# Sharing the PSUM evacuation of the next block's transposed, normalised rows between ScalarE and VectorE in the attention step loop

A Trainium2 kernel in raw Bass, reviewed for correctness before it was run.

## The reference

~~~python
import numpy as np
import jax
import jax.numpy as jnp
def _softmax(x, axis=-1):
    return jax.nn.softmax(x, axis=axis)
def _gelu(x):
    return jax.nn.gelu(x, approximate=True)
def _silu(x):
    return jax.nn.silu(x)
def _sigmoid(x):
    return jax.nn.sigmoid(x)
def _layernorm(x, axis=-1, eps=1e-05):
    m = jnp.mean(x, axis=axis, keepdims=True)
    v = jnp.var(x, axis=axis, keepdims=True)
    return (x - m) / jnp.sqrt(v + eps)
def _scatter_add(tgt, idx, src, axis=0):
    return tgt.at[idx].add(src)
def _segment_sum(src, seg, n):
    return jax.ops.segment_sum(src, seg, n)
kernel_name = 'mk_xattn_ffn_d1_seqx_r4_061e3f'
def setup_inputs(seed: int=0):
    np.random.seed(seed)
    _w = jnp.asarray
    def _rec_inputs():
        import jax
        import jax.numpy as jnp
        _rk = jax.random.key(seed)
        x = -0.0003929 + 0.9999 * jax.random.normal(jax.random.fold_in(_rk, 1), (16, 100, 512), jnp.float32)
        _lenS = 100 - jax.random.randint(jax.random.fold_in(_rk, 7), (16,), 0, max(1, 100 // 4) + 1, jnp.int32)
        _lenS2 = 361 - jax.random.randint(jax.random.fold_in(_rk, 8), (16,), 0, max(1, 361 // 4) + 1, jnp.int32)
        _ctx_2048P = jax.random.normal(jax.random.fold_in(_rk, 11), (16, 16, 512), jnp.float32)
        _ctx_2048c = jax.random.dirichlet(jax.random.fold_in(_rk, 511), 0.3 * jnp.ones((16,), jnp.float32), (16, 361))
        _ctx_2048t = jnp.einsum('bsk,bkd->bsd', _ctx_2048c, _ctx_2048P)
        _ctx_2048t = _ctx_2048t * jax.lax.rsqrt(jnp.mean(jnp.square(_ctx_2048t)) + 1e-12) * 0.953939
        ctx_2048 = -1.39393e-06 + 0.999914 * (_ctx_2048t + 0.3 * jax.random.normal(jax.random.fold_in(_rk, 611), (16, 361, 512), jnp.float32))
        itok_BxS_0_1023 = jax.random.randint(jax.random.fold_in(_rk, 12), (16, 100), 0, 256, jnp.int32)
        return (x, ctx_2048, itok_BxS_0_1023)
    x, ctx_2048, itok_BxS_0_1023 = _rec_inputs()
    def _L0_xattn_setup():
        import jax, jax.numpy as jnp
        import numpy as np
        B, Lq, Lk = (2, 1024, 256)
        Q_DIM, KV_DIM = (512, 512)
        H, HD = (16, 128)
        KVC, QC, R = (128, 192, 64)
        LOOKBACK = 8
        NEG = -1e+30
        def _rope(x, L):
            half = x.shape[-1] // 2
            inv_freq = 1.0 / 10000.0 ** (jnp.arange(half, dtype=jnp.float32) / half)
            ang = jnp.arange(L, dtype=jnp.float32)[:, None] * inv_freq
            cos, sin = (jnp.cos(ang), jnp.sin(ang))
            x1, x2 = (x[..., :half], x[..., half:])
            return jnp.concatenate([x1 * cos - x2 * sin, x1 * sin + x2 * cos], axis=-1)
        key = jax.random.key(seed)
        ks = jax.random.split(key, 11)
        def w(k, shape, fan_in):
            return jax.random.normal(k, shape, jnp.float32) / np.sqrt(fan_in).astype(np.float32)
        return {'q': jax.random.normal(ks[0], (B, Lq, Q_DIM), jnp.float32), 'kv': jax.random.normal(ks[1], (B, Lk, KV_DIM), jnp.float32), 'seg_id': jnp.sort(jax.random.randint(ks[2], (B, Lq), 0, Lk), axis=-1), 'W_kvc': w(ks[3], (KV_DIM, KVC), KV_DIM), 'W_dq': w(ks[4], (Q_DIM, QC), Q_DIM), 'W_uq': w(ks[5], (QC, H * HD), QC), 'W_qr': w(ks[6], (QC, H * R), QC), 'W_uk': w(ks[7], (KVC, H * HD), KVC), 'W_kr': w(ks[8], (KVC, R), KVC), 'W_uv': w(ks[9], (KVC, H * HD), KVC), 'W_o': w(ks[10], (H * HD, Q_DIM), H * HD)}
    _L0_xattn_all = _L0_xattn_setup()
    _L0_xattn_in = {k: v for k, v in _L0_xattn_all.items() if k in ('W_kvc', 'W_dq', 'W_uq', 'W_qr', 'W_uk', 'W_kr', 'W_uv', 'W_o')}
    del _L0_xattn_all
    def _L0_ffn_setup():
        import jax, jax.numpy as jnp
        import numpy as np
        HIDDEN = 512
        INTER = 1408
        B, S = (2, 512)
        def _ternary(key, shape):
            return jax.random.randint(key, shape, -1, 2).astype(jnp.float32)
        key = jax.random.key(seed)
        ks = jax.random.split(key, 7)
        x = jax.random.normal(ks[0], (B, S, HIDDEN), dtype=jnp.float32)
        gate_w = _ternary(ks[1], (INTER, HIDDEN))
        up_w = _ternary(ks[2], (INTER, HIDDEN))
        down_w = _ternary(ks[3], (HIDDEN, INTER))
        gate_s = jax.random.uniform(ks[4], (INTER,), minval=0.01, maxval=0.1, dtype=jnp.float32)
        up_s = jax.random.uniform(ks[5], (INTER,), minval=0.01, maxval=0.1, dtype=jnp.float32)
        down_s = jax.random.uniform(ks[6], (HIDDEN,), minval=0.01, maxval=0.1, dtype=jnp.float32)
        return {'x': x, 'gate_w': gate_w, 'up_w': up_w, 'down_w': down_w, 'gate_s': gate_s, 'up_s': up_s, 'down_s': down_s}
    _L0_ffn_all = _L0_ffn_setup()
    _L0_ffn_in = {k: v for k, v in _L0_ffn_all.items() if k in ('gate_w', 'up_w', 'down_w', 'gate_s', 'up_s', 'down_s')}
    del _L0_ffn_all
    return {'x': x, 'ctx_2048': ctx_2048, 'itok_BxS_0_1023': itok_BxS_0_1023, 'L0_xattn_W_kvc': _L0_xattn_in['W_kvc'], 'L0_xattn_W_dq': _L0_xattn_in['W_dq'], 'L0_xattn_W_uq': _L0_xattn_in['W_uq'], 'L0_xattn_W_qr': _L0_xattn_in['W_qr'], 'L0_xattn_W_uk': _L0_xattn_in['W_uk'], 'L0_xattn_W_kr': _L0_xattn_in['W_kr'], 'L0_xattn_W_uv': _L0_xattn_in['W_uv'], 'L0_xattn_W_o': _L0_xattn_in['W_o'], 'L0_ffn_gate_w': _L0_ffn_in['gate_w'], 'L0_ffn_up_w': _L0_ffn_in['up_w'], 'L0_ffn_down_w': _L0_ffn_in['down_w'], 'L0_ffn_gate_s': _L0_ffn_in['gate_s'], 'L0_ffn_up_s': _L0_ffn_in['up_s'], 'L0_ffn_down_s': _L0_ffn_in['down_s']}
def reference(x, ctx_2048, itok_BxS_0_1023, L0_xattn_W_kvc, L0_xattn_W_dq, L0_xattn_W_uq, L0_xattn_W_qr, L0_xattn_W_uk, L0_xattn_W_kr, L0_xattn_W_uv, L0_xattn_W_o, L0_ffn_gate_w, L0_ffn_up_w, L0_ffn_down_w, L0_ffn_gate_s, L0_ffn_up_s, L0_ffn_down_s):
    import jax
    import jax.numpy as jnp
    def _L0_xattn_ref(q, kv, seg_id, W_kvc, W_dq, W_uq, W_qr, W_uk, W_kr, W_uv, W_o):
        import jax, jax.numpy as jnp
        import numpy as np
        B, Lq, Lk = (2, 1024, 256)
        Q_DIM, KV_DIM = (512, 512)
        H, HD = (16, 128)
        KVC, QC, R = (128, 192, 64)
        LOOKBACK = 8
        NEG = -1e+30
        def _rope(x, L):
            half = x.shape[-1] // 2
            inv_freq = 1.0 / 10000.0 ** (jnp.arange(half, dtype=jnp.float32) / half)
            ang = jnp.arange(L, dtype=jnp.float32)[:, None] * inv_freq
            cos, sin = (jnp.cos(ang), jnp.sin(ang))
            x1, x2 = (x[..., :half], x[..., half:])
            return jnp.concatenate([x1 * cos - x2 * sin, x1 * sin + x2 * cos], axis=-1)
        b, lq, _ = q.shape
        lk = kv.shape[1]
        kv_c = kv @ W_kvc
        q_c = q @ W_dq
        q_nope = (q_c @ W_uq).reshape(b, lq, H, HD).transpose(0, 2, 1, 3)
        q_rope = (q_c @ W_qr).reshape(b, lq, H, R).transpose(0, 2, 1, 3)
        k_nope = (kv_c @ W_uk).reshape(b, lk, H, HD)
        v = (kv_c @ W_uv).reshape(b, lk, H, HD)
        k_rope = kv_c @ W_kr
        q_rope = _rope(q_rope, lq)
        k_rope = _rope(k_rope, lk)
        scale = 1.0 / np.sqrt(HD + R).astype(np.float32)
        scores = (jnp.einsum('bhqd,bkhd->bhqk', q_nope, k_nope) + jnp.einsum('bhqr,bkr->bhqk', q_rope, k_rope)) * scale
        k_ids = jnp.arange(lk)[None, None, :]
        qs = seg_id[:, :, None]
        good = (k_ids <= qs) & (k_ids >= qs - LOOKBACK)
        scores = jnp.where(good[:, None, :, :], scores, NEG)
        attn = jax.nn.softmax(scores, axis=-1)
        out = jnp.einsum('bhqk,bkhd->bqhd', attn, v).reshape(b, lq, H * HD)
        return out @ W_o
    def _L0_ffn_ref(x, gate_w, up_w, down_w, gate_s, up_s, down_s):
        import jax, jax.numpy as jnp
        import numpy as np
        HIDDEN = 512
        INTER = 1408
        B, S = (2, 512)
        def _ternary(key, shape):
            return jax.random.randint(key, shape, -1, 2).astype(jnp.float32)
        b, s, h = x.shape
        xf = x.reshape(b * s, h)
        g = jnp.einsum('th,ih->ti', xf, gate_w) * gate_s
        u = jnp.einsum('th,ih->ti', xf, up_w) * up_s
        hdn = jax.nn.silu(g) * u
        out = jnp.einsum('ti,hi->th', hdn, down_w) * down_s
        return out.reshape(b, s, -1)
    x = x + _L0_xattn_ref(_layernorm(x, axis=-1), ctx_2048, itok_BxS_0_1023, L0_xattn_W_kvc, L0_xattn_W_dq, L0_xattn_W_uq, L0_xattn_W_qr, L0_xattn_W_uk, L0_xattn_W_kr, L0_xattn_W_uv, L0_xattn_W_o)
    x = x + _L0_ffn_ref(_layernorm(x, axis=-1), L0_ffn_gate_w, L0_ffn_up_w, L0_ffn_down_w, L0_ffn_gate_s, L0_ffn_up_s, L0_ffn_down_s)
    return x
_drawn_inputs = setup_inputs
def setup_inputs(seed=0):
    import zlib
    import numpy as np
    out = dict(_drawn_inputs(seed))
    spreads = {}
    factors = {}
    for name, (base, spread) in spreads.items():
        noise = np.random.default_rng([zlib.crc32(name.encode()), seed]).standard_normal(out[name].shape)
        drawn = base * np.exp(spread * noise) if base else spread * noise
        out[name] = jnp.asarray(drawn.astype(out[name].dtype))
    for name, factor in factors.items():
        out[name] = (out[name] * factor).astype(out[name].dtype)
    return out
~~~

## The kernel before

This version passed the check below.

Parts that the change does not touch are left out, as marked.

~~~python
from contextlib import ExitStack
import numpy as np
import concourse.bass as bass
from concourse import mybir
F32 = mybir.dt.float32
F32R = mybir.dt.float32r
I32 = mybir.dt.int32
U16 = mybir.dt.uint16
BF16 = mybir.dt.bfloat16
ALU = mybir.AluOpType
ACT = mybir.ActivationFunctionType
AX = mybir.AxisListType
P = 128
NB, LQ, LK, D = 16, 100, 361, 512
H, HD, R = 16, 128, 64
KVC, QC = 128, 192
LOOKBACK = 8
WIN = LOOKBACK + 1
NEG = -1e30
SCALE = 1.0 / float((HD + R) ** 0.5)
EPS = 1e-5
INTER = 1408
KC = D // P
TOK = NB * LQ
GQ = 7
GK = GQ * WIN
HALF = P // 2
GR = P
GROUPS = 3
GSTART = (0, 13, 26)
STEP = 40
STEPS = 8
TB = STEP * STEPS
BLOCKS = TOK // TB
BG = STEPS * GROUPS
ALLG = BLOCKS * BG
PERIOD = 5
HH = H // 2
SR = GQ * HH
SK = 2 * SR
LT = 80
NLT = TB // LT
ROW = KVC + R
KT = 3
TROWS = KT * P
SLOTS = STEPS
FAR = -2.0 ** 127
SPOTS = 2 * (GQ + 1)
MEANS = WIN
FIRST_ROW = LOOKBACK
FIRST_SEQS = (TB + LQ - 1) // LQ
WTOK = 2 * GQ * GROUPS
WSTEPS = 3
WROWS = WSTEPS * WTOK
WSETS = (STEPS + WSTEPS - 1) // WSTEPS
IC = INTER // P
WR = 2 * KC * P + D
FRONT = 7
EARLY = 3
POOL_PARTS = (3, 5, 7, 9)
DVE_PARTS = tuple(c for c in range(IC) if c not in POOL_PARTS)
RING = 4
AHEAD = 3
# ... lines 64 to 68 left out
def build(nc, a):
    with ExitStack() as whole:
        def sb(name, shape, dt=F32, stack=whole):
            return stack.enter_context(nc.sbuf_tensor(name, shape, dt))
        def sem(name):
            return whole.enter_context(nc.semaphore(name))
        table = nc.dram_tensor("kv_table", [FIRST_ROW + NB * TROWS, ROW], F32, kind="Internal").ap()
        x1 = nc.dram_tensor("x1_rows", [TOK, D], F32, kind="Internal").ap()
        ps = whole.enter_context(nc.psum_tensor("ps", [P, 8, 512], F32))
        ident = sb("ident", [P, P])
        rows = sb("rows", [LT, NLT, D])
        with ExitStack() as plain:
            rowsT32 = sb("rowsT32", [P, KC, TB], F32, plain)
# ... lines 82 to 85 left out
        ln_f = NormStage("lnf", sb, sem, rows, rowsT, four, ps, ident)
        sums = [sb(f"residual{i}", [LT, D]) for i in range(2)]
        scale = sb("ffn_scale", [P, 2 * IC + KC])
        low_mass = sb("low_mass", [P, IC])
# ... lines 90 to 125 left out
class Fetch:
# ... lines 127 to 130 left out
    def start(self, pool, table, k, idx):
# ... lines 132 to 135 left out
        ).then_inc(self.landed[k], 16)
def compress(pe, b, m, w, rowsT, ps, ln, qc_mm):
    pe.wait_ge(ln.hi_ok, Count(NLT)(b, NLT))
    for c in range(KC):
        last = pe.matmul(ps[:, m, 0:TB], w["wdq"][:, c, m * P:(m + 1) * P], rowsT[:, c, :],
# ... lines 141 to 147 left out
def build_setup(nc, block, sem, a, w, ps, ident, table, rows, rowsT, four, ln, qc_mm, fetch):
    with ExitStack() as ctx:
        def sb(name, shape, dt=F32, stack=ctx):
            return stack.enter_context(nc.sbuf_tensor(name, shape, dt))
        RAWS = 4
        UQ, UK, UV, QR, WO = 0, 2 * P, 3 * P, 4 * P, 5 * P
        HW = WO + D
# ... lines 155 to 207 left out
        def _(sp):
# ... lines 209 to 226 left out
            load_ctx(3, 3)
            sp.dma_start(rows[:, :, :], a["x"][0:TB, :].rearrange("(t p) d -> p t d", p=LT)).then_inc(x_in, 16)
            with sp.Fori(0, NB // 4 - 1) as q:
                for i in range(4):
# ... lines 231 to 241 left out
        def _(pool):
# ... lines 243 to 271 left out
            for n in range(NB):
# ... lines 273 to 283 left out
                if n == 7:
                    ln.root(pool, 0)
        @block.scalar
        def _(act):
# ... lines 288 to 330 left out
            for t in range(NLT):
                ln.high(act, 0, t, (0, 1))
        @block.vector
        def _(dve):
# ... lines 335 to 339 left out
            def key_mask_piece(k):
                if k == 0:
                    link(dve.tensor_copy(wanted[:, :], segm[:, :]))
                elif k == 1:
                    link(dve.tensor_scalar(wanted[:, :], wanted[:, :], edge_of[:, 0:1], None, ALU.add))
                elif k == 2:
                    link(dve.tensor_scalar(inside[:, :], wanted[:, :], 0.0, float(LK - 1), ALU.max, ALU.min))
                elif k == 3:
                    link(dve.tensor_tensor(inside[:, :], inside[:, :], wanted[:, :], ALU.not_equal))
                else:
                    dve.tensor_scalar(w["edge"][:, :, :].rearrange("p s x -> p (s x)"), inside[:, :],
                                      edge_of[:, 1:2], None, ALU.mult).then_inc(edge_ok, 1)
# ... lines 352 to 392 left out
            def turn(n, q, i):
# ... lines 394 to 398 left out
                if n == 1:
                    index_work()
                elif 4 <= n < NLT + 7:
                    ln.piece(dve, 0, n - 4, x_in)
                elif NLT + 7 <= n:
                    key_mask_piece(n - NLT - 7)
            for n in range(NB):
# ... lines 406 to 408 left out
        def _(pe):
# ... lines 410 to 431 left out
                        pe.matmul(ps[:, b + t, 0:ROW], lo[i][:, c, t * P:(t + 1) * P],
                                  wkv[:, c, 0:ROW], start=False, stop=False, skip_group_check=True)
                    last = high(t, KC - 1)
                last.then_inc(mm, 1)
                hd = hw[i % 2]
                pe.wait_ge(hw_in[i % 2], 16 * (2 * q + i // 2 + 1))
                if later or n >= 1:
                    pe.wait_ge(l_lo, 2 * n)
                    pe.wait_ge(v_lo, 1 * n)
                for k in range(2):
                    last = pe.matmul(ps[:, 6, k * P:(k + 1) * P], hd[:, UQ + k * P:UQ + (k + 1) * P],
                                     hd[:, UK:UK + P], start=True, stop=True)
                last.then_inc(l_mm, 1)
                pe.matmul(ps[:, 7, :], hd[:, UV:UV + P], hd[:, WO:HW], start=True, stop=True).then_inc(v_mm, 1)
            turns(pe, turn)
            pe.wait_ge(tab_sum, NB - 1)
            pe.wait_ge(const_in, 80)
            for t in range(NLT):
                ln.turn(pe, 0, t, (0, 1))
            for m in range(2):
                compress(pe, 0, m, w, rowsT, ps, ln, qc_mm)
    return Setup(mm, v_mm, l_lo, v_lo, r_lo, tab_sum, tab_done, front_in, const_in, edge_ok)
class NormStage:
    def __init__(self, tag, sb, sem, rows, t_hi, t_lo, ps, ident):
        self.rows, self.t_hi, self.t_lo, self.ps, self.ident = rows, t_hi, t_lo, ps, ident
        self.st = sb(f"{tag}_st", [LT, NLT, 6])
        self.mv = sb(f"{tag}_mv", [LT, NLT, 2])
        self.var = sb(f"{tag}_var", [LT, NLT])
        self.rstd = sb(f"{tag}_rstd", [LT, NLT])
        self.power = sb(f"{tag}_power", [LT, NLT])
        self.stats_ok, self.power_ok, self.aggr_ok, self.var_ok, self.rstd_ok, self.norm_ok, self.turned, \
            self.hi_ok, self.lo_ok = (
                sem(f"{tag}_{s}") for s in ("stats", "power", "aggr", "var", "rstd", "norm", "turned", "hi", "lo"))
        self.read = self.hi_ok if t_lo is None else self.lo_ok
        self.c4, self.c1 = Count(NLT), Count(1)
    def stats(self, dve, b, t):
        dve.bn_stats(self.st[:, t, :], self.rows[:, t, :]).then_inc(self.stats_ok, 1)
    def variance(self, dve, b):
        dve.wait_ge(self.stats_ok, self.c4(b, NLT))
        dve.memset(self.power[:, :], -0.5).then_inc(self.power_ok, 1)
        for t in range(NLT):
            dve.bn_aggr(self.mv[:, t, :], self.st[:, t, :]).then_inc(self.aggr_ok, 1)
        dve.wait_ge(self.aggr_ok, self.c4(b, NLT))
        dve.tensor_scalar(self.var[:, :], self.mv[:, :, 1], EPS, None, ALU.add).then_inc(self.var_ok, 1)
    def root(self, pool, b):
        pool.wait_ge(self.power_ok, self.c1(b, 1))
        pool.wait_ge(self.var_ok, self.c1(b, 1))
        pool.tensor_tensor(self.rstd[:, :], self.var[:, :], self.power[:, :], ALU.pow).then_inc(self.rstd_ok, 1)
    def normalise(self, dve, b, t):
        dve.wait_ge(self.rstd_ok, self.c1(b, 1))
        dve.tensor_scalar(self.rows[:, t, :], self.rows[:, t, :], self.mv[:, t, 0:1],
                          self.rstd[:, t:t + 1], ALU.subtract, ALU.mult).then_inc(self.norm_ok, 1)
    def turn(self, pe, b, t, banks):
        pe.wait_ge(self.norm_ok, self.c4(b, t + 1))
        if t >= 2:
            pe.wait_ge(self.read, self.c4(b, t - 1))
        for c in range(KC):
            last = pe.transpose(self.ps[:, banks[t % 2], c * LT:(c + 1) * LT],
                                self.rows[:, t, c * P:(c + 1) * P], self.ident[0:LT, 0:LT])
        last.then_inc(self.turned, 1)
    def _bank(self, t, banks):
        return self.ps[:, banks[t % 2], 0:KC * LT].rearrange("p (c t) -> p c t", c=KC)
    def high(self, act, b, t, banks):
        act.wait_ge(self.turned, self.c4(b, t + 1))
        act.activation(self.t_hi[:, :, t * LT:(t + 1) * LT], self._bank(t, banks), ACT.Copy).then_inc(self.hi_ok, 1)
    def low(self, dve, b, t, banks):
        dve.wait_ge(self.hi_ok, self.c4(b, t + 1))
        cols = slice(t * LT, (t + 1) * LT)
        dve.tensor_tensor(self.t_lo[:, :, cols], self._bank(t, banks), self.t_hi[:, :, cols].bitcast(F32),
                          ALU.subtract).then_inc(self.lo_ok, 1)
    def piece(self, dve, b, n, x_in, loads=1):
        if n == 0:
            dve.wait_ge(x_in, 16 * loads)
        if n < NLT:
            self.stats(dve, b, n)
        elif n == NLT:
            self.variance(dve, b)
        else:
            for t in range(2):
                self.normalise(dve, b, 2 * (n - NLT - 1) + t)
def blocks_of(eng, body):
    body(0, True, False)
    with eng.Fori(1, BLOCKS - 1) as b:
        body(b, False, False)
    body(BLOCKS - 1, False, True)
def unrolled(eng, body):
    for b in range(BLOCKS):
        body(b, b == 0, b == BLOCKS - 1)
def ffn_high(ffn, c):
    return ffn["hi_front"][:, c, :] if c < FRONT else ffn["hi_back"][:, c - FRONT, :]
class Residual:
    def __init__(self, tag, sem, rows, src, dst):
        self.src, self.dst, self.rows = src, dst, rows
        self.loaded = [sem(f"{tag}_in{i}") for i in range(2)]
        self.summed = sem(f"{tag}_sum")
        self.stored = [sem(f"{tag}_out{i}") for i in range(2)]
    def _tile(self, ap, b, t):
        return ap[bass.ds(b * TB + t * LT, LT), :]
    def load(self, sp, b, t, fresh=False):
        i = t % 2
        if not fresh:
            sp.wait_ge(self.stored[i], b * 32 + 16 * (t // 2))
        sp.dma_start(self.rows[i][:, :], self._tile(self.src, b, t)).then_inc(self.loaded[i], 16)
    def store(self, sp, b, t):
        sp.wait_ge(self.summed, Count(NLT)(b, t + 1))
        sp.dma_start(self._tile(self.dst, b, t), self.rows[t % 2][:, :]).then_inc(self.stored[t % 2], 16)
    def start(self, sp, b, fresh=False):
        self.load(sp, b, 0, fresh)
        self.load(sp, b, 1, fresh)
    def rest(self, sp, b):
        for t in range(0, NLT, 2):
            self.store(sp, b, t)
            self.store(sp, b, t + 1)
            if t + 2 < NLT:
                self.load(sp, b, t + 2)
                self.load(sp, b, t + 3)
    def add(self, dve, b, t, done, bank):
        i = t % 2
        dve.wait_ge(self.loaded[i], b * 32 + 16 * (t // 2) + 16)
        dve.wait_ge(done, Count(NLT)(b, t + 1))
        dve.tensor_tensor(self.rows[i][:, :], bank, self.rows[i][:, :], ALU.add).then_inc(self.summed, 1)
    def finish(self, sp):
        for s in self.stored:
            sp.wait_ge(s, 32 * BLOCKS)
def build_attention(nc, block, ctx, a, w, ffn, ps, ident, table, x1, rows, rowsT, four, low_mass, ln, ln_f,
                    sums, qc_mm, fetch, setup):
    def sb(name, shape, dt=F32, stack=ctx):
        return stack.enter_context(nc.sbuf_tensor(name, shape, dt))
    def sem(name):
        return ctx.enter_context(nc.semaphore(name))
    E = 2 * GROUPS
# ... lines 563 to 583 left out
    ctx.enter_context(nc.sbuf_tensor("shared_space", [P, 2 * E * GK + 2 * GROUPS * SK + 32], F32))
# ... lines 585 to 609 left out
    oh_ok, ol_ok, oh_mm, o_mm, oT_act, oT_dve, bt_mm = (
        sem(s) for s in ("oh_ok", "ol_ok", "oh_mm", "o_mm", "oT_act", "oT_dve", "bt_mm"))
    c1, c2, c4, c8, c16, c12, c24 = (Count(n) for n in (1, 2, NLT, STEPS, 16, 12, 24))
    def gathered(b):
        return 16 * 2 * GROUPS * (b + 1)
    def rows_in(b):
        return 16 * (b + 1)
    q_out = [("lat", h) for h in range(H)] + [("rope", h) for h in range(HH)]
    def tiles_at(s):
        return {STEPS - 3: (0, 1), STEPS - 2: (2, 3)}.get(s, ())
    def key_bank(s):
        return 4 if s == 1 else 2
    def q_bank(o):
        return o % 4 if o < 20 else o - 16
    def q_dst(o):
        kind, h = q_out[o]
        return q_lat[:, h % 2, :, h // 2] if kind == "lat" else q_rope[:, :, h]
    def side_tokens(s, side):
        gap = GSTART[1] - GSTART[0]
# ... lines 629 to 632 left out
    def turn_back(pe, b):
        pe.wait_ge(oT_act, c2(b, 2))
        pe.wait_ge(oT_dve, c2(b, 2))
        for t in range(NLT):
            for c in range(KC):
                last = pe.transpose(ps[0:LT, 4 + t, c * P:(c + 1) * P], oT[:, c, t * LT:(t + 1) * LT],
                                    ident[:, :])
            last.then_inc(bt_mm, 1)
    def add_back(dve, b, t):
        res.add(dve, b, t, bt_mm, ps[0:LT, 4 + t, :])
    def split_high(act, c):
        act.wait_ge(ffn_in[c], 16)
# ... lines 645 to 662 left out
    def _(sp):
        def body(b, first, last):
            if first:
# ... lines 666 to 673 left out
                for s in range(WSTEPS):
                    spread(0, s, True)
            sp.wait_ge(ln.turned, c4(b, NLT))
            if not last:
                sp.dma_start(rows[:, :, :], a["x"][bass.ds((b + 1) * TB, TB), :]
                             .rearrange("(t p) d -> p t d", p=LT)).then_inc(x_in, 16)
            else:
                for s in res.stored:
                    sp.wait_ge(s, 32)
                sp.dma_start(rows[:, :, :], x1[0:TB, :].rearrange("(t p) d -> p t d", p=LT)
                             ).then_inc(ffn_x_in, 16)
            if not first:
# ... lines 686 to 708 left out
    def _(pool):
# ... lines 710 to 745 left out
        def body(b, first, last):
            if first:
# ... lines 748 to 758 left out
                for s in range(2, STEPS):
                    rotate(0, s, True)
            else:
                for s in range(2):
                    rotate(b, s, False)
# ... lines 764 to 766 left out
            if not last:
# ... lines 768 to 770 left out
                gather(b + 1, 1)
                ln.root(pool, b + 1)
                gather(b + 1, 2)
        unrolled(pool, body)
# ... lines 775 to 782 left out
    def _(pe):
        def query(b, o):
            kind, h = q_out[o]
            if 4 <= o < 20:
                pe.wait_ge(q_dve if o % 2 else q_act, c12(b, (o - 4) // 2 + 1))
            if kind == "lat":
                v, hs = "wl", slice(h, h + 1)
            else:
                v, hs = "wr", slice(2 * h, 2 * h + 2)
            parts = ((f"{v}_hi", qc_hi), (f"{v}_hi", qc_lo), (f"{v}_lo", qc_hi),
# ... lines 793 to 797 left out
        def turn_keys(b, s):
            pe.wait_ge(rot_ok, c8(b, s + 1))
            if s >= 2:
                pe.wait_ge(t_ev, c8(b, 1 if s == 2 else s))
                pe.wait_ge(tr_ev, c8(b, 1 if s == 2 else s))
            for g in range(GROUPS):
                last = pe.transpose(ps[:, key_bank(s) + 1, g * GR:(g + 1) * GR],
# ... lines 805 to 864 left out
        def body(b, first, last_block):
# ... lines 866 to 875 left out
            for o in range(4, len(q_out)):
                if o >= 20 and not first:
                    pe.wait_ge(res.summed, c4(b - 1, o - 19))
                if o == 22:
                    pe.wait_ge(q_act, c12(b, 10))
# ... lines 881 to 894 left out
            for s in range(STEPS):
# ... lines 896 to 905 left out
                if s + AHEAD + 1 < STEPS:
                    turn_keys(b, s + AHEAD + 1)
                for t in tiles_at(s):
                    if last_block:
                        ln_f.turn(pe, 0, t, (2, 3))
                    else:
                        ln.turn(pe, b + 1, t, (2, 3))
            if not last_block:
                pe.wait_ge(s_red, c16(b, 16))
                compress(pe, b + 1, 0, w, rowsT, ps, ln, qc_mm)
                compress(pe, b + 1, 1, w, rowsT, ps, ln, qc_mm)
            for h in range(H):
                pe.wait_ge(oh_ok, c16(b, h + 1))
# ... lines 919 to 931 left out
    def _(act):
# ... lines 933 to 935 left out
                act.activation(dst[:, :], ps[:, m, 0:TB], ACT.Copy).then_inc(qc_hi_ok, 1)
        def take_rope_keys(b, s):
            act.wait_ge(tr_mm, c8(b, s + 1))
            if s >= 2:
                act.wait_ge(s_mm, c16(b, 2 * s - 2))
            act.activation(ktr[s % 2][:, :], ps[:, key_bank(s) + 1, 0:GROUPS * GR], ACT.Copy).then_inc(tr_ev, 1)
        def take_latent_keys(b, s):
            act.wait_ge(t_mm, c8(b, s + 1))
            act.activation(ktn[s % 2][:, :], ps[:, key_bank(s), 0:GROUPS * GR], ACT.Copy).then_inc(t_ev, 1)
        def exps(b, s):
            act.wait_ge(s_sub, c8(b, s + 1))
            act.activation(ex[s % 2][:, :, :], sd[s % 2][:, :, :], ACT.Exp, scale=SCALE).then_inc(s_exp, 1)
        def take_probs(b, s):
            act.wait_ge(p_mm, c8(b, s + 1))
            for side in range(2):
                act.activation(pt[s % 2][side * HALF:side * HALF + GK, :], ps[0:GK, 4 + side, 0:GROUPS * SK],
                               ACT.Copy).then_inc(p_ev, 1)
        def take_values(b, s):
            act.wait_ge(av_mm, c8(b, s + 1))
            for side in range(2):
                if side:
                    act.wait_ge(lat_ev, c16(b, 2 * s + 1))
                act.activation(
                    side_tokens(s, side), ps[:, 6 + side, 0:GROUPS * SK].rearrange("p (g e r) -> p g e r", g=GROUPS, e=2),
                    ACT.Copy).then_inc(lat_ev, 1)
        def high_latent(b, h):
            if h >= RING:
                act.wait_ge(oh_mm, c16(b, h - RING + 1))
                act.wait_ge(ol_ok, c16(b, h - RING + 1))
            act.activation(o_hi[h % RING], q_lat[:, h % 2, :, h // 2], ACT.Copy).then_inc(oh_ok, 1)
        def body(b, first, last):
            if first:
                split_compressed(b)
                act.wait_ge(setup.tab_done, NB)
                act.wait_ge(setup.front_in, 16)
                act.wait_ge(setup.r_lo, 2 * NB)
            for o in range(0, len(q_out), 2):
                if o == 22:
                    take_rope_keys(b, 0)
                    take_latent_keys(b, 0)
                act.wait_ge(q_mm, c24(b, o + 1))
                act.activation(q_dst(o), ps[:, q_bank(o), 0:TB], ACT.Copy).then_inc(q_act, 1)
            take_rope_keys(b, 1)
            take_latent_keys(b, 1)
            for s in range(2, AHEAD + 1):
                take_rope_keys(b, s)
                exps(b, s - 2)
                take_latent_keys(b, s)
            take_probs(b, 0)
            for s in range(STEPS):
                if s and s + AHEAD < STEPS:
                    take_rope_keys(b, s + AHEAD)
                if s + AHEAD - 1 < STEPS:
                    exps(b, s + AHEAD - 1)
                if s and s + AHEAD < STEPS:
                    take_latent_keys(b, s + AHEAD)
                if s:
                    take_values(b, s)
                if s + 1 < STEPS:
                    take_probs(b, s + 1)
                if s == 0:
                    take_values(b, s)
                for t in tiles_at(s):
                    if last:
                        ln_f.high(act, 0, t, (2, 3))
                    else:
                        ln.high(act, b + 1, t, (2, 3))
            act.wait_ge(lat_ev, c16(b, 16))
            for h in range(RING):
                high_latent(b, h)
            if not last:
                split_compressed(b + 1)
            for h in range(RING, H):
                high_latent(b, h)
                if last and h % 3 == 0:
                    sum_halves(act, POOL_PARTS[(h - 6) // 3])
                if last and h % 3 == 2 and h >= 8:
                    split_high(act, (h - 8) // 3)
            act.wait_ge(o_mm, c16(b, H))
            for m in (0, 2):
                act.activation(oT[:, m, :], ps[:, 4 + m, 0:TB], ACT.Copy).then_inc(oT_act, 1)
        unrolled(act, body)
    @block.vector
    def _(dve):
        def split_compressed(b):
            for m, (hi, lo) in enumerate(((qc_hi, qc_lo), (q2_hi, q2_lo))):
                dve.wait_ge(qc_hi_ok, c2(b, m + 1))
                dve.tensor_tensor(lo[:, :], ps[:, m, 0:TB], hi[:, :].bitcast(F32),
                                  ALU.subtract).then_inc(qc_lo_ok, 1)
        def window(b, s):
            for e in range(2):
                dve.wait_ge(s_mm, c16(b, 2 * s + e + 1))
                dve.tensor_reduce(sc[:, e * GROUPS:(e + 1) * GROUPS, :],
                                  ps[:, e, 0:GROUPS * GK].rearrange("p (g q j) -> p g j q", g=GROUPS, q=GQ),
                                  AX.X, ALU.max).then_inc(s_red, 1)
            dve.wait_ge(s_red, c16(b, 2 * s + 2))
            dve.tensor_reduce(mx[:, :], sc[:, :, :], AX.X, ALU.max).then_inc(s_max, 1)
            dve.wait_ge(s_max, c8(b, s + 1))
            dve.tensor_tensor(sd[s % 2][:, :, :], sc[:, :, :],
                              mx[:, :].unsqueeze(2).to_broadcast([P, E, WIN]),
                              ALU.subtract).then_inc(s_sub, 1)
        def probs(b, s):
            dve.wait_ge(s_exp, c8(b, s + 1))
            dve.tensor_reduce(tot[:, :], ex[s % 2][:, :, :], AX.X, ALU.add).then_inc(s_sum, 1)
            dve.wait_ge(s_sum, c8(b, s + 1))
            dve.reciprocal(inv[:, :], tot[:, :]).then_inc(s_inv, 1)
            dve.wait_ge(s_inv, c8(b, s + 1))
            dve.tensor_tensor(pn[:, :, :], ex[s % 2][:, :, :],
                              inv[:, :].unsqueeze(2).to_broadcast([P, E, WIN]),
                              ALU.mult).then_inc(s_pn, 1)
            dve.wait_ge(s_pn, c8(b, s + 1))
            if s >= 2:
                dve.wait_ge(p_mm, c8(b, s - 1))
            dve.tensor_tensor(
                pf[s % 2][:, :, :].rearrange("p x (q j) -> p x q j", q=GQ),
                pn[:, :, :].unsqueeze(2).to_broadcast([P, E, GQ, WIN]),
                w["mask"][:, :].rearrange("p (q j) -> p q j", q=GQ).unsqueeze(1)
                .to_broadcast([P, E, GQ, WIN]), ALU.mult).then_inc(pf_ok, 1)
        def low_latent(b, h):
            dve.wait_ge(oh_ok, c16(b, h + 1))
            if h >= RING:
                dve.wait_ge(o_mm, c16(b, h - RING + 1))
            dve.tensor_tensor(o_lo[h % RING], q_lat[:, h % 2, :, h // 2], o_hi[h % RING].bitcast(F32),
                              ALU.subtract).then_inc(ol_ok, 1)
        adds, stats = (5, 7, 13, 17), (3, 9, 15, 21)
        def next_norm(b, last, piece):
            if last:
                ln_f.piece(dve, 0, piece, ffn_x_in)
            else:
                ln.piece(dve, b + 1, piece, x_in, loads=b + 1)
        def body(b, first, last):
            if first:
                split_compressed(b)
                dve.wait_ge(setup.const_in, 80)
                dve.wait_ge(setup.tab_done, NB)
                dve.wait_ge(setup.front_in, 16)
            for o in range(1, len(q_out), 2):
                dve.wait_ge(q_mm, c24(b, o + 1))
                dve.tensor_copy(q_dst(o), ps[:, q_bank(o), 0:TB]).then_inc(q_dve, 1)
                if o in adds and not first:
                    add_back(dve, b - 1, adds.index(o))
                if o in stats:
                    next_norm(b, last, stats.index(o))
            for s in range(AHEAD - 1):
                window(b, s)
                probs(b, s)
            for s in range(STEPS):
                if s + AHEAD - 1 < STEPS:
                    window(b, s + AHEAD - 1)
                    probs(b, s + AHEAD - 1)
                if NLT <= s + 1 < NLT + 3:
                    next_norm(b, last, s + 1)
                if last:
                    for t in tiles_at(s):
                        ln_f.low(dve, 0, t, (2, 3))
            for h in range(RING):
                low_latent(b, h)
            if not last:
                split_compressed(b + 1)
            for h in range(RING, H):
                low_latent(b, h)
                if last and h % 2 == 1 and (h - RING) // 2 < len(DVE_PARTS):
                    join_bits(dve, DVE_PARTS[(h - RING) // 2], bits_dve)
            if last:
                for c in DVE_PARTS[(H - RING) // 2:]:
                    join_bits(dve, c, bits_dve)
            dve.wait_ge(o_mm, c16(b, H))
            for m in (1, 3):
                dve.tensor_copy(oT[:, m, :], ps[:, 4 + m, 0:TB]).then_inc(oT_dve, 1)
        unrolled(dve, body)
    return (res, turn_back, add_back, ffn_x_in, split_high, split_low, whi_ok, wlo_pool, wlo_dve, bits_act, bits_dve)
def build_ffn(nc, block, ctx, a, ffn, ps, ident, x1, rows, rowsT, four, ln, sums, scale, attention,
              low_mass, low_any, low_flag):
    def sem(name):
        return ctx.enter_context(nc.semaphore(name))
    w_lo, h_hi, h_lo, act_g, hf, oT = (ffn[s] for s in ("lo", "h_hi", "h_lo", "silu", "hidden", "yT"))
    xT_hi, xT_lo = rowsT, four
    (attn_res, attn_turn_back, attn_add_back, x_in, split_high, split_low, whi_ok, wlo_pool, wlo_dve, bits_act,
     bits_dve) = attention
    s_in, tail_in, tail_out = sem("scale_in"), sem("tail_in"), sem("tail_out")
    any_step, any_mm, flag_ok = (sem(s) for s in ("any_step", "any_mm", "flag_ok"))
    res = Residual("fres", sem, sums, x1, a["out"])
    g_mm, u_mm, silu_ok, hf_ok, hh_ok, hl_ok, d_mm, d_act, d_dve, y_mm = (
        sem(s) for s in ("g_mm", "u_mm", "silu_ok", "hf_ok", "hh_ok", "hl_ok", "d_mm", "d_act", "d_dve", "y_mm"))
    cI, c4, c2 = Count(IC), Count(NLT), Count(2)
    @block.sync
    def _(sp):
        def body(b, first, last):
            if not last:
                sp.wait_ge(ln.turned, c4(b, NLT))
                sp.dma_start(rows[:, :, :], x1[bass.ds((b + 1) * TB, TB), :]
                             .rearrange("(t p) d -> p t d", p=LT)).then_inc(x_in, 16)
            if first:
                attn_res.rest(sp, BLOCKS - 1)
                attn_res.finish(sp)
            else:
                res.rest(sp, b - 1)
            res.start(sp, b, fresh=first)
        sp.dma_start(scale[:, :], a["ffn_scale"]).then_inc(s_in, 16)
        for s in attn_res.stored:
            sp.wait_ge(s, 64)
        blocks_of(sp, body)
        tail = x1[bass.ds((BLOCKS - 1) * TB, TB), :], a["out"][bass.ds((BLOCKS - 1) * TB, TB), :]
        sp.wait_ge(ln.turned, NLT * BLOCKS)
        for t in range(2, NLT):
            sp.dma_start(rows[:, t, :], tail[0][t * LT:(t + 1) * LT, :]).then_inc(tail_in, 16)
        for t in range(2):
            res.store(sp, BLOCKS - 1, t)
        for t in range(2, NLT):
            sp.wait_ge(res.summed, NLT * (BLOCKS - 1) + t + 1)
            sp.dma_start(tail[1][t * LT:(t + 1) * LT, :], rows[:, t, :]).then_inc(tail_out, 16)
        for s in res.stored:
            sp.wait_ge(s, 32 * (BLOCKS - 1) + 16)
        sp.wait_ge(tail_out, 16 * (NLT - 2))
    @block.gpsimd
    def _(pool):
        with pool.Fori(1, BLOCKS) as b:
            ln.root(pool, b)
    def wt(part, c, which, k):
        cols = slice(which * KC * P + k * P, which * KC * P + (k + 1) * P)
        return ffn_high(ffn, c)[:, cols] if part == "hi" else w_lo[:, c, cols]
    @block.tensor
    def _(pe):
        def turn_back(b, t):
# ... lines 1160 to 1162 left out
            if t >= 2:
                pe.wait_ge(res.summed, c4(b, t - 1))
            for k in range(KC):
                last = pe.transpose(ps[0:LT, 6 + t % 2, k * P:(k + 1) * P],
                                    oT[:, k, t * LT:(t + 1) * LT], ident[:, :])
            last.then_inc(y_mm, 1)
        def flag_product():
# ... lines 1170 to 1174 left out
        def low_part_made(c):
            if c in POOL_PARTS:
                pe.wait_ge(wlo_pool, POOL_PARTS.index(c) + 1)
            else:
                pe.wait_ge(wlo_dve, DVE_PARTS.index(c) + 1)
        def body(b, first, last_block, some_low):
            pe.wait_ge(ln.lo_ok, c4(b, NLT))
            for c in range(IC):
                if first:
# ... lines 1184 to 1193 left out
                for which in range(2):
                    if c >= 2:
                        pe.wait_ge(hf_ok if which else silu_ok, cI(b, c - 1))
                    for k in range(KC):
                        product(which, "hi", xT_lo, k, start=(k == 0), stop=False)
# ... lines 1199 to 1210 left out
                if not first and c in (0, 3):
                    for t in ((0, 1) if c == 0 else (2, 3)):
                        turn_back(b - 1, t)
            for m in range(KC):
                if m >= 2:
                    pe.wait_ge(d_dve if m % 2 else d_act, c2(b, m // 2))
                def product(part, xs, c, **flags):
                    return pe.matmul(ps[:, 4 + m % 2, 0:TB], wt(part, c, 2, m), xs[:, c, :],
# ... lines 1219 to 1231 left out
                if m < 2 and not last_block:
                    ln.turn(pe, b + 1, 2 * m, (6, 7))
                    ln.turn(pe, b + 1, 2 * m + 1, (6, 7))
            if last_block:
                for t in range(NLT):
# ... lines 1237 to 1243 left out
    def _(act):
# ... lines 1245 to 1247 left out
        def body(b, first, last):
# ... lines 1249 to 1259 left out
            for m in range(KC):
                if m % 2 == 0:
                    act.wait_ge(d_mm, c4(b, m + 1))
                    act.activation(oT[:, m, :], ps[:, 4 + m % 2, 0:TB], ACT.Copy,
                                   scale=scale[:, 2 * IC + m:2 * IC + m + 1]).then_inc(d_act, 1)
                if m < 2 and not last:
                    ln.high(act, b + 1, 2 * m, (6, 7))
                    ln.high(act, b + 1, 2 * m + 1, (6, 7))
        act.wait_ge(s_in, 16)
        blocks_of(act, body)
    @block.vector
    def _(dve):
# ... lines 1272 to 1286 left out
        def add_back(b, t):
            res.add(dve, b, t, y_mm, ps[0:LT, 6 + t % 2, :])
        def body(b, first, last):
            for c in range(IC):
# ... lines 1291 to 1304 left out
                if not first and c in (0, 3):
                    for t in ((0, 1) if c == 0 else (2, 3)):
                        add_back(b - 1, t)
                if c >= IC - 7 and not last:
                    ln.piece(dve, b + 1, c - IC + 7, x_in, loads=b + 2)
            low(b, IC - 1)
            for m in range(KC):
                if m % 2:
                    dve.wait_ge(d_mm, c4(b, m + 1))
                    dve.tensor_scalar(oT[:, m, :], ps[:, 4 + m % 2, 0:TB],
                                      scale[:, 2 * IC + m:2 * IC + m + 1], None, ALU.mult).then_inc(d_dve, 1)
                if m < 2 and not last:
                    ln.low(dve, b + 1, 2 * m, (6, 7))
                    ln.low(dve, b + 1, 2 * m + 1, (6, 7))
            if last:
                add_back(b, 0)
                add_back(b, 1)
                dve.wait_ge(tail_in, 16 * (NLT - 2))
                for t in range(2, NLT):
                    dve.wait_ge(y_mm, c4(b, t + 1))
                    dve.tensor_tensor(rows[:, t, :], ps[0:LT, 6 + t % 2, :], rows[:, t, :],
                                      ALU.add).then_inc(res.summed, 1)
        dve.wait_ge(s_in, 16)
# ... lines 1328 to 1372 left out
def kernel(x, ctx_2048, itok_BxS_0_1023, L0_xattn_W_kvc, L0_xattn_W_dq, L0_xattn_W_uq, L0_xattn_W_qr,
# ... lines 1374 to 1403 left out
    for name in arrays:
        arrays[name] = np.ascontiguousarray(arrays[name])
        aps[name] = nc.dram_tensor(name + "_dram", arrays[name].shape, mybir.dt.from_np(arrays[name].dtype),
                                   kind="ExternalInput").ap()
    aps["out"] = nc.dram_tensor("out_dram", [TOK, D], F32, kind="ExternalOutput").ap()
# ... lines 1409 to 1412 left out
~~~

## The change

While attention runs block `b`, the four normalised row tiles of block `b + 1` are transposed into PSUM banks 2 and 3 and copied to `rowsT` for the next `compress`. ScalarE used to make all four copies in steps 5 and 6, next to its exponentials and its probability and value evacuations. The change leaves tiles 0 and 1 on ScalarE and gives tiles 2 and 3 to VectorE through a new `high_by_vector`, because VectorE has no window or softmax work left by then. Both paths wait on `turned` and count into `hi_ok`, so the waits in `turn` and `compress` keep their numbers.

~~~diff
--- before.py
+++ after.py
@@ -493,8 +493,11 @@
         return self.ps[:, banks[t % 2], 0:KC * LT].rearrange("p (c t) -> p c t", c=KC)
     def high(self, act, b, t, banks):
         act.wait_ge(self.turned, self.c4(b, t + 1))
         act.activation(self.t_hi[:, :, t * LT:(t + 1) * LT], self._bank(t, banks), ACT.Copy).then_inc(self.hi_ok, 1)
+    def high_by_vector(self, dve, b, t, banks):
+        dve.wait_ge(self.turned, self.c4(b, t + 1))
+        dve.tensor_copy(self.t_hi[:, :, t * LT:(t + 1) * LT], self._bank(t, banks)).then_inc(self.hi_ok, 1)
     def low(self, dve, b, t, banks):
         dve.wait_ge(self.hi_ok, self.c4(b, t + 1))
         cols = slice(t * LT, (t + 1) * LT)
         dve.tensor_tensor(self.t_lo[:, :, cols], self._bank(t, banks), self.t_hi[:, :, cols].bitcast(F32),
@@ -997,9 +1000,9 @@
                     take_values(b, s)
                 for t in tiles_at(s):
                     if last:
                         ln_f.high(act, 0, t, (2, 3))
-                    else:
+                    elif t < 2:
                         ln.high(act, b + 1, t, (2, 3))
             act.wait_ge(lat_ev, c16(b, 16))
             for h in range(RING):
                 high_latent(b, h)
@@ -1084,11 +1087,13 @@
                     window(b, s + AHEAD - 1)
                     probs(b, s + AHEAD - 1)
                 if NLT <= s + 1 < NLT + 3:
                     next_norm(b, last, s + 1)
-                if last:
-                    for t in tiles_at(s):
+                for t in tiles_at(s):
+                    if last:
                         ln_f.low(dve, 0, t, (2, 3))
+                    elif t >= 2:
+                        ln.high_by_vector(dve, b + 1, t, (2, 3))
             for h in range(RING):
                 low_latent(b, h)
             if not last:
                 split_compressed(b + 1)
~~~

## The check

The check is the build for the chip, then a run in the instruction-level simulator with its race detector on. The run must end, and the outputs must be finite and agree with the reference within bounds. The ways it can end:

A. it passes
B. a data race: two accesses to the same memory (SBUF, PSUM or DRAM) that nothing orders, a PSUM bank conflict among them
C. a semaphore race: a wait that different increments can meet, or an increment or clear that is not ordered with a wait and can change what the wait sees
D. deadlock or hang: instructions wait on each other for ever, whether the build finds the cycle, the simulator stops, or the run times out
E. NaN or inf turns up in an output or on the way
F. wrong values: finite, but they differ from the reference by more than the check allows
G. a read of memory that was never written or still holds another tile's data, or an access out of bounds
H. the build refuses the kernel: no space, an operand or instruction that the hardware rules do not allow, or a check of the builder such as low-precision accumulation
I. the chip stops the program with an error

## The review, before the run

**Semaphore totals.** Each block still adds four to `hi_ok`: two from `elif t < 2: ln.high(...)` and two from `elif t >= 2: ln.high_by_vector(...)`. `compress` waits for `Count(NLT)(b, NLT)`, the full count, so it needs both engines' increments whatever their order. This wait is safe. Block 0 in the setup and the `last` path through `ln_f` keep one producer for `hi_ok`.

**Partial waits on `hi_ok`.** `compress` waits only on `ln.hi_ok`, and nothing shown in the setup or attention code calls `ln.low`. So `ln` appears to be built without `t_lo`, and `self.read` is `hi_ok`. In `turn`, `if t >= 2: pe.wait_ge(self.read, self.c4(b, t - 1))` protects the reuse of banks `(2, 3)`. Let N = 4(b+1) for the next block.
- `turn(2)` rewrites bank 2 and waits for N+1. Only ScalarE's tile 0 can supply it. VectorE cannot increment until `turned` reaches N+3, which `turn(2)` itself produces. Safe.
- `turn(3)` rewrites bank 3 and waits for N+2. The intended increment is ScalarE's tile 1, the reader of bank 3. After `turn(2)`, VectorE's tile 2 may also increment. Tile 0 plus tile 2 gives N+2 while tile 1 is unread.

Before the change this could not happen, because one in-order engine made the increments in tile order.

**Is tile 1 ordered before tile 2 by another path?** Tile 1 needs `turned >= N+2`, and tile 2 needs `turned >= N+3`; neither needs the other.
- On ScalarE, step 5 runs `exps(7)`, `take_values(5)`, `take_probs(6)`, then `high` 0 and 1. Step 6 runs `take_values(6)` and `take_probs(7)`.
- An implied order would need PE or VectorE to wait on one of those step-6 results before `turn(2)` or the tile 2 copy.
- VectorE's last ScalarE input is `s_exp` for step 7, issued before the highs.
- PE's step-6 lines are hidden. Values for step 6 and the probability turn for step 7 should need only `p_ev` and `lat_ev` from `take_probs(6)` and `take_values(5)`, which also precede the highs.

No visible line closes the gap.

**Consequence.** PE could transpose tile 3 into bank 3 while ScalarE still reads tile 1 there. The Trainium skill's PSUM page says such an overlap on one bank and quadrant raises a collision and can give wrong reads. Even if the simulated timing has ScalarE finish first, the threshold can be met by different unordered increments, so a happens-before detector should report the semaphore. A bank race is the same fault seen from the data side.

**Deadlock.** VectorE waits in step 6 after `window(7)`, `probs(7)` and the last `normalise`. PE therefore has `pf_ok` and `norm_ok`, and ScalarE has `s_sub`. `turn(3)` needs two increments that both arrive. No cycle.

**Reuse of `rowsT`.** The old readers are the earlier `compress` matmuls on PE, which precede the new transposes in PE order. Waiting on `turned` covers VectorE's writes. The engines write disjoint columns.

**Banks 2 and 3 otherwise.** The last `turn_keys` in the loop is at step 3. The next query writes to these banks follow `compress`, which waits for all four copies.

**Operands.** The copy reads PSUM as `[P, KC, LT]` and writes the same shape. VectorE already copies PSUM to SBUF in `dve.tensor_copy(q_dst(o), ...)`. The values are plain copies, and both buffers are written before they are read.

**Least trusted place:** the N+2 wait in `turn(b + 1, 3)`. Separate semaphores per engine, as with `q_act` and `q_dve`, or a VectorE wait for N+2 on `hi_ok` before tile 2, would close it.

Chances: A 0.11, B 0.13, C 0.70, D 0.02, E 0.00, F 0.02, G 0.01, H 0.01, I 0.00.

Forecast: C

## The result

The version failed with a semaphore race.

~~~text
SemaphoreRace: DVE (I-7745) increments semaphore 107:lnq_hi from 6 to 7 and is not ordered after PE (I-2720)'s wait for it >= 6, which can be met by Activation (I-6735) (incremented it to 6) and also by this update: on hardware the wait may pass after either.
~~~

## The repair

A later version passed the same check. Against the failing version:

~~~diff
--- before.py
+++ after.py
@@ -490,18 +490,19 @@
                                 self.rows[:, t, c * P:(c + 1) * P], self.ident[0:LT, 0:LT])
         last.then_inc(self.turned, 1)
     def _bank(self, t, banks):
         return self.ps[:, banks[t % 2], 0:KC * LT].rearrange("p (c t) -> p c t", c=KC)
     def high(self, act, b, t, banks):
         act.wait_ge(self.turned, self.c4(b, t + 1))
         act.activation(self.t_hi[:, :, t * LT:(t + 1) * LT], self._bank(t, banks), ACT.Copy).then_inc(self.hi_ok, 1)
     def high_by_vector(self, dve, b, t, banks):
         dve.wait_ge(self.turned, self.c4(b, t + 1))
+        dve.wait_ge(self.hi_ok, self.c4(b, t))
         dve.tensor_copy(self.t_hi[:, :, t * LT:(t + 1) * LT], self._bank(t, banks)).then_inc(self.hi_ok, 1)
     def low(self, dve, b, t, banks):
         dve.wait_ge(self.hi_ok, self.c4(b, t + 1))
         cols = slice(t * LT, (t + 1) * LT)
         dve.tensor_tensor(self.t_lo[:, :, cols], self._bank(t, banks), self.t_hi[:, :, cols].bitcast(F32),
                           ALU.subtract).then_inc(self.lo_ok, 1)
     def piece(self, dve, b, n, x_in, loads=1):
         if n == 0:
             dve.wait_ge(x_in, 16 * loads)
~~~

## Why

The fault is a counting semaphore that now has two producers, while one of its waits for a partial count can be met by either.

**Who increments.** `hi_ok` was incremented by ScalarE alone, in tile order, so a count of k meant that the first k tiles had been read. The change moves tiles 2 and 3 to VectorE through `high_by_vector`, which ends in `.then_inc(self.hi_ok, 1)`. ScalarE keeps tiles 0 and 1 under `elif t < 2:`.

**Who waits for part of the count.** In `turn`, PE runs `pe.wait_ge(self.read, self.c4(b, t - 1))` for `t >= 2` before it overwrites bank `banks[t % 2]`. Without `t_lo`, `read` is `hi_ok`. The tool's name `lnq_hi` fits this.

**The numbers.** `NLT` is 320 / 80 = 4. Reading `Count(4)(b, k)` as 4b + k, block 0 leaves `hi_ok` at 4. During body 0 the tiles of block 1 should take it to 5, 6, 7 and 8. `turn(pe, 1, 3, ...)` waits for 4 + 2 = 6, so that ScalarE has read tile 1 out of bank 3. Among the waits printed, it is PE's only one for 6, so it is I-2720.

**The order of events.**
- In PE order, `turn` for tile 2 waits for 5, transposes into bank 2 and raises `turned` to 7. PE then reaches the wait for 6 in `turn` for tile 3.
- VectorE's copy of tile 2 waits only for `turned >= 7`. PE supplies that before its wait for 6, so VectorE's increment is not ordered after that wait.
- ScalarE's copy of tile 1 waits only for `turned >= 6`. No printed line puts it before VectorE's copy of tile 2, and the message says that VectorE's update too can meet the wait.

In this run ScalarE came first and "incremented it to 6", then VectorE went from 6 to 7. In the other order tile 0 gives 5 and VectorE's tile 2 gives 6. PE then passes while tile 1 is still unread in bank 3. The 6-to-7 increment must be tile 2, because tile 3's copy needs `turned >= 8`, which PE raises only after the wait.

**The repair.** One line is added to `high_by_vector`: `dve.wait_ge(self.hi_ok, self.c4(b, t))`. For tile 2 of block 1 it waits for 6. VectorE has not yet incremented for this block, so only ScalarE's two copies can bring the count to 6. VectorE's increment therefore follows both, and PE's wait for 6 again means that tiles 0 and 1 have been read. This removes the bank hazard as well as the report, so it is a cure. ScalarE's two copies do not wait for VectorE's copy of tile 2, so no cycle arises, and the repaired version passed.

For tile 3 the same line waits for 7, which includes VectorE's own copy of tile 2. The partial wait for 6 is already past by then, since `turned >= 8` follows it. Whether the added wait could be limited to tile 2 is not run. The full-count wait in `compress` was never at risk: it needs all four increments in any order.

The evidence does not settle whether the bad order ever occurs under realistic timing. The run shown had the good order.

## On a chip

It can do harm. If ScalarE's copy of tile 1 ends after VectorE's copy of tile 2, PE's wait can pass early and PE can write bank 3 while ScalarE reads it, and the Trainium skill's PSUM page says that such an overlap raises a collision error and gives wrong data. The printed code leaves that order open, but ScalarE's single copy would have to outlast PE's transposes of tile 2 and VectorE's copy; no chip run or timing is shown.

## The review in hindsight

The review named both the fault and the letter. The deciding step was to treat full-count and partial-count waits separately. It cleared `compress`, then listed what could satisfy each wait in `turn`, and found "Tile 0 plus tile 2 gives N+2 while tile 1 is unread." With N = 4 that is the wait for 6 in the message, with the same three engines.

It also cleared the neighbouring wait in `turn(2)` for the right reason: VectorE cannot increment before `turn(2)` has raised `turned`. Its choice of C over B held as well. The run kept the good order, and the checker objected to the ambiguity of the semaphore.

One link rested on inference. The search for another ordering path relied on step-6 PE lines that are left out, and said so. The search was needed: `turned` reaches N+3 in PE order before PE's wait for N+2, so `turned` does not order VectorE's increment after that wait, but a hidden PE wait before `turn(2)` on ScalarE work issued after tile 1 would still have put tile 1 first. The message, which says that VectorE's update too can meet the wait, agrees with the review's inference that there is no such wait.

One of the two cures it offered, "a VectorE wait for N+2 on `hi_ok` before tile 2", is what the repair does for tile 2.

## What to carry to other kernels

When work is moved from one engine to another and both increment the same semaphore, list every wait on it and ask which sets of increments can reach each threshold. For a wait for the full total, check that no increment of a later round can arrive before it is met. A wait for part of the total may have relied on the old engine's program order, so check whether the second producer's increment can stand in for one of the first's. The passing version makes the second producer wait for the first one's count.
